# A change to a kernel

A Trainium2 kernel in Tile for eight cores. Each change is traced through the code before it is run; then its result is given, and at the end why.

## The inputs

From the reference program:

~~~python
kernel_name = 'mk_xattn_ffn_d1_seqx_r4_92d52c'
~~~

The reference program's inputs, by name, type and shape, before any split over the cores:

~~~text
x: bfloat16 [16, 256, 512]
ctx_2048: bfloat16 [16, 256, 512]
L0_ffn_W1: bfloat16 [2048, 512]
L0_ffn_W2: bfloat16 [512, 2048]
~~~

## The kernel

This version passes the check below.

~~~python
import numpy as np
from contextlib import ExitStack
import concourse.bass as bass
from concourse import mybir
from concourse.replica_groups import PhysicalAddress, get_dma_mask_from_physical, logical_to_physical_core_id
from concourse.masks import make_identity
F32 = mybir.dt.float32
BF16 = mybir.dt.bfloat16
I16 = mybir.dt.int16
I32 = mybir.dt.int32
ALU = mybir.AluOpType
ACT = mybir.ActivationFunctionType
AX = mybir.AxisListType
P = 128
GROUPS = [list(range(8))]
ALL = ("core_a", "core_b", "hbm")
PSUM = bass.MemoryType.PSUM
def input_shard_spec():
    return {
        "x": (ALL, None, None),
        "ctx_2048": (ALL, None, None),
        "L0_ffn_W1": (ALL, None),
        "L0_ffn_W2": (None, ALL),
    }
REDO = 'res x bs hi_ lo_ av ve r nm xm am ma mb mx qs xi dq xq fl xc z th g ab m gp hm sf sb sp sc rsb hd gi gc dn y'.split()
SAFE = 1e26
SEND = (mybir.EngineType.Pool,)
ORDER = """
c0 x2 c1 x0 c2 x1 c3 w1 x3 w2 wz wu4 wu1 wu18 st0 wu2 ag0 wu23 ve0 wab1 wp10 rs0 vp0 wp11 wc10 ap0 vc0 wp20
wab2 st2 s000 e000 s001 st1 wu22 e001 vp1 ag2 ag1 st3 s002 vp2 e002 ag3 s003 ve vc1 rs vp3 vc2 e003 s010 wc11
ap1 e010 s011 vc3 ap3 e011 pw ap2 s012 own e012 sendp parts s013 e013 s100 tot mw th pv00 lo10 wc20/ACT lo11
hi11 tn11 s101 e100 nr00 hi20 pv01 e101 hi10 s102 tn10 nr01 sendw10 s103 all10 sendw11 e102 lo20/DVE res0 e103
tn20 s110 bs0 e110 s111 sendw20 av0 hi_0 pv10 ve20 e111 ma0 lo_0 all11 r20 s112 s113 nr10 e112 x10/DVE wp21
e113 s200 mb0 mx0 qs0 xi0 dq0 wc21/ACT s201 xq0 all20 pv11 lo21/DVE e200 hi21 fl0 e201 nr11 xc0/ACT s202 s203
tn21 res1 e202 e203 sendw21 lo_1 z00 all21 bs1 av1 th00 pv20 hi_1 ve21 ma1 mb1 x11 r21 nr20 s210 z03 g00 e210
th03 s211 s212 ab00 g03 e211 z01 s213 e212 mx1 dq1 qs1 z02 xi1 e213 xq1 th01 s300 pv21 g01 th02 nr21 s301 e300
fl1 res2 g02 e301 s302 ab01 bs2 s303 xc1/ACT z10 e302 av2 e303 nm2 x12/DVE ve22 ab02 z11 r22 xm2 pv30 th10
ab03 am2 th11 nr30 s310 e310 s311 m10 wu20 mx2 wu21 qs2 g10 gp0 dq2 e311 s312 xi2 wu16 e312 g11 s313 z13
xq2/ACT hm0 sf0 fl2 e313 sb0 rsb0 sp0 ab10 xc2/ACT sc0 z12 gi03/DVE gi01/Pool pv31 gi00 th13 th12 gc00 gi02
g13 nr31 dn000 bad gc03 res3 gc02/DVE gc01 flagp g12 flag bs3 dn001 branch x13 av3 nm3 ve23 dn002 xm3 r23 ab11
am3 z20 mx3 dq3 qs3 xi3 xq3/ACT ab12 g20 ab13 z21 m11 ab20 fl3 xc3/ACT gp1 hm1 dn003 sf1 sb1 g21 sp1 rsb1 hd1
sc1 z31 gi11 gi13 gi10 gc10 z30 gc11/ACT ab21 gi12 gc13/ACT hd0 dn100 gc12 m12 g30 y00 g31 gp2 ab30 dn101 hm2
ys00 ab31 z32 yr00 sf2 sb2 sp2 rsb2 gi23 g32 z33 ab32 g33 hd2 dn102 gi20 ab33 gc20/ACT out00 dn103 m13 gc23
dn200 gi21 gc21 gi22 gc22/Pool y10 gp3 hm3 ys10 dn201 sf3 sb3 rsb3 yr10 hd3 sp3 gi30 dn202 gc30/Pool gi33
gc33/Pool dn203 gi31 gc31/Pool gi32 dn300 gc32/Pool y20 out10 dn301 ys20 yr20 dn302 dn303 y30 dn310 ys30 dn311
yr30 dn312 dn313 y31 out20 ys31 yr31 out30 out31
""".split()
class Plan:
    INIT = {"ACT": 2.95, "Pool": 2.1}
    def __init__(self, slots):
        self.ops, self.slots, self.done = {}, slots, []
    def pending(self, name):
        return any(name in o["frees"] and n not in self.done for n, o in self.ops.items())
    def add(self, name, eng, dur, deps, fn, alloc=None, frees=(), bias=0.0, alts={}):
        assert name not in self.ops, name
        self.ops[name] = dict(
            name=name, eng=eng, dur=dur, deps=list(deps), fn=fn, alloc=alloc, frees=list(frees), bias=bias, alts=alts
        )
    def run(self):
        order = [n.split("/") for n in ORDER]
        for n, *eng in order:
            if eng:
                assert eng[0] in self.ops[n]["alts"]
                self.ops[n]["eng"] = eng[0]
        names = [n for n, *_ in order]
        assert sorted(names) == sorted(n for n in self.ops if n in names or not n.startswith("wu"))
        for n in names:
            assert all(d in self.done for d in self.ops[n]["deps"]), n
            self.done.append(n)
            self.ops[n]["fn"]()
class Kernel:
    def __init__(self, tc, ins, outs, es):
        self.tc, self.nc = tc, tc.nc
        self.x, self.ctx, self.w1, self.w2 = ins["x"], ins["ctx_2048"], ins["L0_ffn_W1"], ins["L0_ffn_W2"]
        self.out = outs[0]
        pool = lambda name, bufs, **kw: es.enter_context(tc.tile_pool(name=name, bufs=bufs, **kw))
        self.const = pool("const", 1)
        self.work = pool("work", 2)
        self.small = pool("small", 4)
        self.quad = pool("quad", 4)
        self.ps = {tag: pool("ps_" + tag, 2, space=PSUM) for tag in "saf"}
        self.v = {}
    def eng(self, name):
        return getattr(self.nc, {"DVE": "vector", "Pool": "gpsimd", "ACT": "scalar"}[self.plan.ops[name]["eng"]])
    def copy(self, name, out, in_):
        e = self.eng(name)
        (e.copy if e is self.nc.scalar else e.tensor_copy)(out, in_)
    def c(self, name, shape, dt):
        if self.redo:
            return self.v[name]
        t = self.const.tile(shape, dt, name=name)
        self.v[name] = t
        return t
    def w(self, name, shape, dt, tag):
        if self.redo and self.plan.pending(name):
            return self.v[name]
        tag = "r" + tag if self.redo else tag
        pool = self.quad if tag.endswith("gp") else self.work
        t = pool.tile(shape, dt, tag=tag, name=name)
        self.v[name] = t
        return t
    def s(self, name, n=1, dt=F32):
        if self.redo:
            return self.v[name]
        t = self.const.tile([P, n], dt, name=name)
        self.v[name] = t
        return t
    def p(self, name, shape, dt, tag):
        if self.redo and self.plan.pending(name):
            return self.v[name]
        tag = "s" if self.redo else tag
        t = self.ps[tag].tile(shape, dt, tag=tag, name=name)
        self.v[name] = t
        return t
    def send(self, dst, src, key, pattern="R p f -> S p R f"):
        recv = self.cc.sems[self.sent]
        self.sent += 1
        inc = self.cc.remote_dma_broadcast_einops(dst, src, remote_sem=recv, repeat=pattern)
        self.cc.wait_inc(recv, inc, acquire=[dst])
    def gather(self, every, mine, rows):
        nc, recv = self.nc, self.cc.sems[self.sent]
        self.sent += 1
        for arm in self.tc.SwitchCoreId([mybir.EngineType.Pool, mybir.EngineType.SP]):
            rank = arm.logical % 8
            phys = [logical_to_physical_core_id(arm.logical - rank + r, arm.node_id_4) for r in range(8)]
            masks = [get_dma_mask_from_physical(p, phys[0]) for p in phys]
            if rank:
                to = PhysicalAddress.from_phys(phys[0])
                self.cc.remote_dma(
                    every[:, rank],
                    mine,
                    remote_sem=recv,
                    pid=to.pnc,
                    routing_id=to.rid,
                    dma_engine_mask=masks[rank],
                )
            else:
                self.cc.wait_inc(recv, sum(m.bit_count() for m in masks[1:]), acquire=[every])
                nc.sync.dma_start(out=rows[:, 0], in_=mine)
                nc.sync.dma_start(out=rows[:, 1:8], in_=every[:, 1:8])
    def load(self):
        nc, c = self.nc, self.c
        xr = self.x[:, :, :].rearrange("b (u p) m -> p (b u) m", p=P)
        cr = self.ctx[:, :, :].rearrange("b (u p) m -> p (b u) m", p=P)
        self.xall = c("xall", [P, 4, 512], BF16)
        self.xs = [self.xall[:, t] for t in range(4)]
        self.call = c("call", [P, 4, 512], BF16)
        self.cs = [self.call[:, t] for t in range(4)]
        w1t, w2t = c("w1t", [P, 2, 512], BF16), c("w2t", [P, 4, 256], BF16)
        nc.sync.dma_start(out=self.xs[0], in_=xr[:, 0])
        nc.scalar.dma_start(out=w1t[:], in_=self.w1[:, :].rearrange("(j p) d -> p j d", p=P))
        nc.sync.dma_start(out=self.cs[0], in_=cr[:, 0])
        nc.scalar.dma_start(out=w2t[:], in_=self.w2[:, :].rearrange("(k p) f -> p k f", p=P))
        for t in range(1, 4):
            nc.sync.dma_start(out=self.xs[t], in_=xr[:, t])
        for t in range(1, 4):
            nc.sync.dma_start(out=self.cs[t], in_=cr[:, t])
        self.yall = [c(f"yall{t}", [P, 8, 512], BF16) for t in range(4)]
        self.fill = c("fill", [P, 512], BF16)
        nc.vector.memset(self.fill[:].bitcast(F32), 1.0)
        half = self.half = c("half", [P, 4], F32)
        nc.gpsimd.memset(half[:], -0.5)
        warm = c("warm", [P, 2], F32)
        nc.scalar.activation(warm[:, 0:1], half[:, 0:1], ACT.Exp)
        idf = c("idf", [P, P], F32)
        make_identity(nc, idf[:])
        self.idb = c("idb", [P, P], BF16)
        nc.vector.tensor_copy(self.idb[:], idf[:])
        self.ones = c("ones", [P, P], F32)
        nc.vector.memset(self.ones[:], 1.0)
        self.rd = c("rd", [P, 8, 8], F32)
        self.mv = c("mv", [P, 4, 2], F32)
        self.ve = c("ve", [P, 4], F32)
        self.rs = c("rs", [P, 4], F32)
        self.qall = c("qall", [P, 4, 512], BF16)
        self.qn = [self.qall[:, t] for t in range(4)]
        self.vt = [c(f"vt{t}", [P, 4, 4, 33], BF16) for t in range(4)]
        self.at = [c(f"at{t}", [P, 4, P], BF16) for t in range(4)]
        self.x1 = [c(f"xx{t}", [P, 512], F32) for t in range(4)]
        self.xqt = [c(f"xqt{t}", [P, 4, P], BF16) for t in range(4)]
        self.g = 2 * [c(f"g{t}", [P, 16, P], BF16) for t in range(2)]
        self.gf = 2 * [c(f"gf{t}", [P, 16, P], BF16) for t in range(2)]
        for t in range(4):
            nc.gpsimd.memset(self.vt[t][:, :, :, 32:33], 1.0)
        self.parts = c("parts", [P, 8, 2], F32)
        self.all1 = c("all1", [P, 8, 1024], BF16)
        self.all2 = c("all2", [P, 8, 1024], BF16)
    def plan_norm1(self, t):
        nc, add = self.nc, self.plan.add
        def st():
            nc.vector.bn_stats(self.s(f"st{t}", 6)[:], self.xs[t])
        def ag():
            nc.vector.bn_aggr(self.mv[:, t, :], self.v[f"st{t}"][:])
        def ve():
            nc.gpsimd.tensor_scalar(self.ve[:, t : t + 1], self.mv[:, t, 1:2], 1e-5, None, ALU.add)
        def rs():
            nc.gpsimd.tensor_tensor(self.rs[:, t : t + 1], self.ve[:, t : t + 1], self.half[:, 0:1], ALU.pow)
        def ves():
            nc.gpsimd.tensor_scalar(self.ve[:, 1:4], self.mv[:, 1:4, 1], 1e-5, None, ALU.add)
        def rss():
            nc.gpsimd.tensor_tensor(self.rs[:, 1:4], self.ve[:, 1:4], self.half[:, 0:3], ALU.pow)
        def ap():
            nc.vector.tensor_scalar(
                self.qn[t], self.xs[t], self.mv[:, t, 0:1], self.rs[:, t : t + 1], ALU.subtract, ALU.mult
            )
        def vp():
            vp = self.p(f"vp{t}", [P, 512], BF16, "a")
            for c in range(4):
                nc.tensor.transpose(vp[:, c * P : (c + 1) * P], self.cs[t][:, c * P : (c + 1) * P], self.idb[:])
        def vc():
            src = self.v[f"vp{t}"][:].rearrange("p (c h v) -> p c h v", c=4, h=4)
            self.copy(f"vc{t}", self.vt[t][:, :, :, 0:32], src)
        add(f"st{t}", "DVE", 0.6, [f"x{t}"] + (["ap0"] if t else []), st)
        add(f"ag{t}", "DVE", 0.08, [f"st{t}"], ag)
        if t == 0:
            add("ve0", "Pool", 0.18, ["ag0"], ve)
            add("rs0", "Pool", 0.51, ["ve0"], rs)
        if t == 3:
            add("ve", "Pool", 0.18, ["ag1", "ag2", "ag3"], ves)
            add("rs", "Pool", 0.52, ["ve"], rss)
        add(f"ap{t}", "DVE", 0.33, ["rs" if t else "rs0"], ap)
        add(f"vp{t}", "PE", 0.265, [f"c{t}"], vp, alloc="a")
        add(f"vc{t}", "DVE", 0.34, [f"vp{t}"], vc, frees=[f"vp{t}"], alts={"ACT": 0.48})
    def plan_guard(self):
        nc, add = self.nc, self.plan.add
        def bad():
            b, rd = self.c("bad", [P, 2], F32), self.rd[:].rearrange("p a b -> p (a b)")
            junk = self.c("junk", [P, 64], F32)
            for i, (op, limit) in enumerate([(ALU.is_gt, SAFE), (ALU.is_lt, 1.0 / SAFE)]):
                nc.vector.tensor_scalar(junk[:], rd, limit, None, op)
                nc.vector.tensor_reduce(b[:, i : i + 1], junk[:], AX.X, ALU.max)
        def fl():
            f = self.p("flagp", [1, 1], F32, "a")
            for i in range(2):
                nc.tensor.matmul(f[:], self.v["bad"][:, i : i + 1], self.ones[:, 0:1], start=i == 0, stop=i == 1)
        def fc():
            nc.vector.tensor_copy(self.c("flag", [1, 1], I32)[:], self.v["flagp"][:])
        def br():
            flag = self.nc.values_load(self.v["flag"][0:1, 0:1])
            with self.tc.If(flag > 0, preferred_fallthrough_block=False, name="guard"):
                self.safe_attention()
        add("bad", "DVE", 0.6, [f"nr{t}{pr}" for t in range(4) for pr in range(2)], bad)
        add("flagp", "PE", 0.2, ["bad"], fl, alloc="a", bias=8.0)
        add("flag", "DVE", 0.07, ["flagp"], fc, frees=["flagp"])
        add("branch", ("PE", "ACT", "DVE", "Pool"), 0.3, ["flag"], br)
    def safe_attention(self):
        nc, v = self.nc, self.v
        scale = float(1.0 / np.sqrt(32.0))
        buf, used = self.w("fbuf", [P, 4096], BF16, "pexp"), [0]
        def part(n):
            used[0] += n
            return buf[:, used[0] - n : used[0]]
        qn, ct, e, et, qm, am = part(512), part(512), part(512), part(512), part(P), part(P)
        vs = part(528).rearrange("p (c h v) -> p c h v", c=4, h=4)
        at = part(512).rearrange("p (m n) -> p m n", m=4)
        def tile_body(t):
            one = bass.ds(t, 1)
            nc.vector.tensor_copy(qn.unsqueeze(1), self.qall[:, one, :])
            nc.vector.tensor_copy(ct.unsqueeze(1), self.call[:, one, :])
            vp = self.p("fvp", [P, 512], BF16, "s")
            for c in range(4):
                cols = slice(c * P, c * P + P)
                nc.tensor.transpose(vp[:, cols], ct[:, cols], self.idb[:])
            nc.vector.memset(vs[:, :, :, 32:33], 1.0)
            nc.vector.tensor_copy(vs[:, :, :, 0:32], vp[:].rearrange("p (c h v) -> p c h v", c=4, h=4))
            with self.tc.For_i(0, 4) as mc:
                nc.vector.tensor_copy(qm, qn[:, bass.ds(mc * P, P)])
                for j in range(4):
                    rows = slice(32 * j, 32 * j + 32)
                    s = self.p(f"fs{j}", [P, 512], F32, "s")
                    nc.tensor.matmul(s[:], qm[rows, :], ct[rows, :], start=True, stop=True)
                    mx = self.small.tile([P, 1], F32, tag="fmx", name=f"fmx{j}")
                    nc.vector.tensor_reduce(mx[:], s[:], AX.X, ALU.max)
                    nc.vector.tensor_scalar(mx[:], mx[:], -scale, None, ALU.mult)
                    nc.scalar.activation(e, s[:], ACT.Exp, bias=mx[:], scale=scale)
                    ep = self.p(f"fp{j}", [P, 512], BF16, "s")
                    for c in range(4):
                        nc.tensor.transpose(ep[:, c * P : (c + 1) * P], e[:, c * P : (c + 1) * P], self.idb[:])
                    nc.vector.tensor_copy(et, ep[:])
                    o = self.p(f"fo{j}", [P, 33], F32, "s")
                    for c in range(4):
                        nc.tensor.matmul(o[:], et[:, c * P : (c + 1) * P], vs[:, c, j, :], start=c == 0, stop=c == 3)
                    rd = self.small.tile([P, 1], F32, tag="frd", name=f"frd{j}")
                    nc.vector.reciprocal(rd[:], o[:, 32:33])
                    nc.vector.tensor_scalar(am[:, rows], o[:, 0:32], rd[:], None, ALU.mult)
                nc.vector.tensor_copy(at[:, bass.ds(mc, 1), :], am.unsqueeze(1))
            xp = self.p("fx", [P, 512], BF16, "s")
            for mc in range(4):
                nc.tensor.transpose(xp[:, mc * P : (mc + 1) * P], at[:, mc, :], self.idb[:])
            nc.vector.tensor_tensor(self.xall[:, one, :], self.xall[:, one, :], xp[:].unsqueeze(1), ALU.add)
        with self.tc.For_i(0, 4) as t:
            tile_body(t)
        for t in range(4):
            nc.vector.memset(self.at[t][:], 0.0)
        self.redo = True
        for name in list(self.plan.done):
            if name.rstrip("0123456789") in REDO:
                self.plan.ops[name]["fn"]()
        self.redo = False
    def plan_weights(self):
        nc, add, v = self.nc, self.plan.add, self.v
        flat = lambda w: v[f"w{w}t"][:].rearrange("p a b -> p (a b)")
        def ab(w):
            def go():
                if w == 1:
                    self.c("part", [P, 2], F32)
                nc.scalar.activation(
                    self.w(f"junk{w}", [P, 1024], BF16, "ab8")[:], flat(w), ACT.Abs, accum_out=v["part"][:, w - 1 : w]
                )
            return go
        def pw():
            nc.tensor.matmul(self.p("pw", [P, 2], F32, "f")[:], self.ones[:], v["part"][:], start=True, stop=True)
        def own():
            nc.vector.tensor_copy(self.c("own", [P, 2], F32)[:], v["pw"][:])
        def sendp():
            self.send(self.parts[:], v["own"][:], "parts")
        def tot():
            nc.vector.tensor_reduce(self.s("tot", 2)[:], self.parts[:].rearrange("p r f -> p f r"), AX.X, ALU.add)
        def mw():
            self.mw = self.s("mw", 2)
            nc.vector.tensor_scalar(self.mw[:], v["tot"][:], 1.0 / (2048 * 512), 1e-5, ALU.mult, ALU.max)
        def th():
            nc.vector.tensor_scalar(self.s("th", 2)[:], self.mw[:], 0.5, None, ALU.mult)
            nc.vector.tensor_scalar(self.s("nth", 2)[:], self.mw[:], -0.5, None, ALU.mult)
        def tp(w, h):
            def go():
                pt = self.p(f"wp{w}{h}", [P, 512], BF16, "f")
                src = flat(w)
                for k in range(4):
                    o = h * 512 + k * P if w == 1 else k * 256 + h * P
                    nc.tensor.transpose(pt[:, k * P : (k + 1) * P], src[:, o : o + P], self.idb[:])
            return go
        def cp(w, h):
            def go():
                self.copy(f"wc{w}{h}", self.c(f"wc{w}{h}", [P, 512], BF16)[:], v[f"wp{w}{h}"][:])
            return go
        def hi(w, h):
            def go():
                t = self.w(f"hi{w}{h}", [P, 512], BF16, "hi")
                self.eng(f"hi{w}{h}").tensor_scalar(t[:], v[f"wc{w}{h}"][:], v["th"][:, w - 1 : w], None, ALU.is_gt)
            return go
        def lo(w, h):
            def go():
                t = self.w(f"lo{w}{h}", [P, 512], BF16, "lo")
                self.eng(f"lo{w}{h}").tensor_scalar(t[:], v[f"wc{w}{h}"][:], v["nth"][:, w - 1 : w], None, ALU.is_lt)
            return go
        def tn(w, h):
            def go():
                t = self.c(f"mine{w}{h}", [P, 512], BF16)
                self.eng(f"tn{w}{h}").tensor_tensor(t[:], v[f"hi{w}{h}"][:], v[f"lo{w}{h}"][:], ALU.subtract)
            return go
        def sw(w, h):
            def go():
                every = (self.all1, self.all2)[w - 1]
                self.send(every[:, :, h * 512 : h * 512 + 512], v[f"mine{w}{h}"][:], f"all{w}{h}")
            return go
        add("wab1", "ACT", 1.04, ["w1"], ab(1))
        add("wab2", "ACT", 1.04, ["w2", "wab1"], ab(2))
        add("pw", "PE", 0.1, ["wab1", "wab2"], pw, alloc="f")
        add("own", "DVE", 0.07, ["pw"], own, frees=["pw"])
        add("sendp", "Pool", 0.1, ["own"], sendp)
        add("parts", "DMA", 0.6, ["sendp"], lambda: None)
        add("tot", "DVE", 0.09, ["parts"], tot)
        add("mw", "DVE", 0.07, ["tot"], mw)
        add("th", "DVE", 0.14, ["mw"], th)
        last = "sendp"
        for w in (1, 2):
            for h in range(2):
                n = f"{w}{h}"
                add("wp" + n, "PE", 0.265, [f"w{w}"], tp(w, h), alloc="f")
                add("wc" + n, "DVE", 0.33, ["wp" + n], cp(w, h), frees=["wp" + n], alts={"ACT": 0.48})
                eng, d1, d2 = ("DVE", 0.26, 0.33) if w == 1 else ("Pool", 1.53, 1.1)
                add("hi" + n, eng, d1, ["wc" + n, "th"], hi(w, h), alloc="hi", alts={} if w == 1 else {"DVE": 0.26})
                add("lo" + n, eng, d1, ["wc" + n, "th"], lo(w, h), alloc="lo", alts={} if w == 1 else {"DVE": 0.26})
                add("tn" + n, eng, d2, ["hi" + n, "lo" + n], tn(w, h), frees=["hi" + n, "lo" + n], alts={} if w == 1 else {"DVE": 0.33})
                add("sendw" + n, "Pool", 0.1, ["tn" + n, last], sw(w, h), bias=40.0 if w == 1 else 0.0)
                add("all" + n, "DMA", 3.2, ["sendw" + n], lambda: None)
                last = "sendw" + n
    def plan_attention(self, t):
        nc, add, v = self.nc, self.plan.add, self.v
        def sc(pr, c):
            def go():
                s = self.p(f"s{t}{pr}{c}", [P, 2, 512], F32, "s")
                for i in range(2):
                    rows = slice(32 * (pr * 2 + i), 32 * (pr * 2 + i) + 32)
                    nc.tensor.matmul(
                        s[:, i, :],
                        self.cs[t][rows, c * P : (c + 1) * P],
                        self.qn[t][rows, :],
                        start=True,
                        stop=True,
                    )
            return go
        def ex(pr, c):
            def go():
                if c == 0:
                    self.w(f"pexp{t}{pr}", [P, 4, 2, 512], BF16, "pexp")
                nc.scalar.activation(
                    v[f"pexp{t}{pr}"][:, c], v[f"s{t}{pr}{c}"][:], ACT.Exp, scale=float(1.0 / np.sqrt(32.0))
                )
            return go
        def pv(pr):
            def go():
                pv = self.p(f"pv{t}{pr}", [P, 2, 4, 33], F32, "a")
                pexp = v[f"pexp{t}{pr}"]
                for i in range(2):
                    for mc in range(4):
                        for c in range(4):
                            nc.tensor.matmul(
                                pv[:, i, mc, :],
                                pexp[:, c, i, mc * P : (mc + 1) * P],
                                self.vt[t][:, c, pr * 2 + i, :],
                                start=c == 0,
                                stop=c == 3,
                            )
            return go
        def nr(pr):
            def go():
                pv = v[f"pv{t}{pr}"]
                rd = self.rd[:, 2 * t + pr].rearrange("p (i m o) -> p i m o", i=2, o=1)
                nc.vector.reciprocal(rd, pv[:, :, :, 32:33])
                nc.vector.tensor_tensor(
                    self.at[t][:].rearrange("p m (i c) -> p i m c", c=32)[:, pr * 2 : pr * 2 + 2],
                    pv[:, :, :, 0:32],
                    rd.to_broadcast([P, 2, 4, 32]),
                    ALU.mult,
                )
            return go
        for pr in range(2):
            for c in range(4):
                n = f"{t}{pr}{c}"
                add("s" + n, "PE", 0.3, [f"ap{t}", f"c{t}"] + self.last_s, sc(pr, c), alloc="s")
                add("e" + n, "ACT", 0.91, ["s" + n] + self.last_e, ex(pr, c), alloc=None if c else "pexp", frees=["s" + n])
                self.last_s, self.last_e = ["s" + n], ["e" + n]
            add(f"pv{t}{pr}", "PE", 0.8, [f"e{t}{pr}3", f"vc{t}"], pv(pr), alloc="a", frees=[f"e{t}{pr}0"])
            add(f"nr{t}{pr}", "DVE", 0.6, [f"pv{t}{pr}"], nr(pr), frees=[f"pv{t}{pr}"])
    def plan_quant1(self, t):
        nc, add, v = self.nc, self.plan.add, self.v
        def res():
            x1p, at = self.p(f"res{t}", [P, 512], F32, "a"), self.at[t]
            nc.tensor.matmul(x1p[:], self.idb[:], self.xs[t], start=True, stop=False, skip_group_check=True)
            for mc in range(4):
                nc.tensor.matmul(
                    x1p[:, mc * P : (mc + 1) * P], at[:, mc, :], self.idb[:], start=False, stop=mc == 3, skip_group_check=True
                )
        def x1():
            self.copy(f"x1{t}", self.x1[t][:], v[f"res{t}"][:])
        def st():
            nc.vector.bn_stats(self.s(f"bs{t}", 6)[:], v[f"res{t}"][:])
        def hi():
            nc.vector.tensor_reduce(self.s(f"hi_{t}")[:], v[f"res{t}"][:], AX.X, ALU.max)
        def lo():
            nc.vector.tensor_reduce(self.s(f"lo_{t}")[:], v[f"res{t}"][:], AX.X, ALU.min)
        def ag():
            nc.vector.bn_aggr(self.s(f"mv2{t}", 2)[:], v[f"bs{t}"][:])
        def ve():
            nc.gpsimd.tensor_scalar(self.s(f"ve2{t}")[:], v[f"mv2{t}"][:, 1:2], 1e-5, None, ALU.add)
        def r2():
            nc.gpsimd.tensor_tensor(self.s(f"r2{t}")[:], v[f"ve2{t}"][:], self.half[:, 0:1], ALU.pow)
        def ma():
            nc.vector.tensor_scalar(
                self.s(f"ma{t}")[:], v[f"hi_{t}"][:], v[f"mv2{t}"][:, 0:1], 1.0 / 127.0, ALU.subtract, ALU.mult
            )
        def mb():
            nc.vector.tensor_scalar(
                self.s(f"mb{t}")[:], v[f"lo_{t}"][:], v[f"mv2{t}"][:, 0:1], -1.0 / 127.0, ALU.subtract, ALU.mult
            )
        def nm():
            nc.vector.tensor_scalar(self.s(f"nm{t}")[:], v[f"mv2{t}"][:, 0:1], -1.0, None, ALU.mult)
        def xm():
            nc.scalar.activation(
                self.w(f"xm{t}", [P, 512], F32, "xm")[:], v[f"res{t}"][:], ACT.Identity, bias=v[f"nm{t}"][:]
            )
        def am():
            nc.vector.tensor_reduce(
                self.s(f"am{t}")[:], v[f"xm{t}"][:], AX.X, ALU.max, apply_absolute_value=True
            )
        def mx2():
            nc.vector.tensor_scalar(self.s(f"mx{t}")[:], v[f"am{t}"][:], 1.0 / 127.0, floor, ALU.mult, ALU.max)
        def xi2():
            nc.vector.tensor_scalar(self.w(f"xi{t}", [P, 512], I16, "xi")[:], v[f"xm{t}"][:], v[f"qs{t}"][:], None, ALU.mult)
        floor = float(1e-5 * np.sqrt(1e-5) / 127.0)
        def mx():
            nc.vector.tensor_scalar(self.s(f"mx{t}")[:], v[f"ma{t}"][:], v[f"mb{t}"][:], floor, ALU.max, ALU.max)
        def qs():
            nc.vector.reciprocal(self.s(f"qs{t}")[:], v[f"mx{t}"][:])
        def xi():
            nc.vector.tensor_scalar(
                self.w(f"xi{t}", [P, 512], I16, "xi")[:], self.x1[t][:], v[f"mv2{t}"][:, 0:1], v[f"qs{t}"][:], ALU.subtract, ALU.mult
            )
        def dq():
            nc.gpsimd.tensor_scalar(
                self.s(f"dq{t}")[:], v[f"mx{t}"][:], v[f"r2{t}"][:], self.mw[:, 0:1], ALU.mult, ALU.mult
            )
        def xq():
            o, i, d = self.w(f"xq{t}", [P, 512], BF16, "xq")[:], v[f"xi{t}"][:], v[f"dq{t}"][:]
            if self.eng(f"xq{t}") is nc.scalar:
                nc.scalar.activation(o, i, ACT.Copy, scale=d)
            else:
                nc.vector.tensor_scalar(o, i, d, None, ALU.mult)
        def fl():
            pt = self.p(f"fl{t}", [P, 512], BF16, "a")
            for k in range(4):
                nc.tensor.transpose(pt[:, k * P : (k + 1) * P], v[f"xq{t}"][:, k * P : (k + 1) * P], self.idb[:])
        def xc():
            self.copy(f"xc{t}", self.xqt[t][:], v[f"fl{t}"][:].rearrange("p (k n) -> p k n", k=4))
        add(f"res{t}", "PE", 0.53, [f"nr{t}0", f"nr{t}1"], res, alloc="a")
        late = t >= 2
        last = [f"bs{t}"] if late else [f"lo_{t}", f"hi_{t}", f"bs{t}"]
        add(f"x1{t}", "ACT", 0.48, last, x1, frees=[f"res{t}"], alts={"DVE": 0.6})
        add(f"bs{t}", "DVE", 0.6, [f"res{t}"], st, frees=[f"res{t}"])
        if not late:
            add(f"hi_{t}", "DVE", 0.6, [f"res{t}"], hi, frees=[f"res{t}"])
            add(f"lo_{t}", "DVE", 0.6, [f"res{t}"], lo, frees=[f"res{t}"])
        add(f"av{t}", "DVE", 0.08, [f"bs{t}"], ag)
        add(f"ve2{t}", "Pool", 0.18, [f"av{t}"], ve)
        add(f"r2{t}", "Pool", 0.51, [f"ve2{t}"], r2)
        if late:
            add(f"nm{t}", "DVE", 0.07, [f"av{t}"], nm)
            add(f"xm{t}", "ACT", 0.48, [f"nm{t}", f"res{t}"], xm, alloc="xm", frees=[f"res{t}"])
            add(f"am{t}", "DVE", 0.6, [f"xm{t}"], am)
            add(f"mx{t}", "DVE", 0.13, [f"am{t}"], mx2)
        else:
            add(f"ma{t}", "DVE", 0.13, [f"hi_{t}", f"av{t}"], ma)
            add(f"mb{t}", "DVE", 0.13, [f"lo_{t}", f"av{t}"], mb)
            add(f"mx{t}", "DVE", 0.13, [f"ma{t}", f"mb{t}"], mx)
        add(f"qs{t}", "DVE", 0.08, [f"mx{t}"], qs)
        if late:
            add(f"xi{t}", "DVE", 0.46, [f"qs{t}"], xi2, alloc="xi", frees=[f"xm{t}"])
        else:
            add(f"xi{t}", "DVE", 0.46, [f"qs{t}", f"x1{t}"], xi, alloc="xi")
        add(f"dq{t}", "Pool", 0.32, [f"mx{t}", f"r2{t}", "mw"], dq)
        add(f"xq{t}", "DVE", 0.27, [f"xi{t}", f"dq{t}"], xq, alloc="xq", frees=[f"xi{t}"], alts={"ACT": 0.48})
        add(f"fl{t}", "PE", 0.265, [f"xq{t}"], fl, alloc="a", frees=[f"xq{t}"])
        add(f"xc{t}", "DVE", 0.34, [f"fl{t}"], xc, frees=[f"fl{t}"], alts={"ACT": 0.48}, bias=(30.0, 20.0, 10.0, 0.0)[t])
    def plan_ffn(self, t):
        nc, add, v = self.nc, self.plan.add, self.v
        late = t >= 2
        n = 8 if t == 2 else 4
        parts = 16 // n
        g, gf = self.g[t], self.gf[t]
        gain = 1.0 if late else 0.5
        place = ("DVE", "ACT", "DVE", "ACT") if late else ("DVE", "Pool", "Pool", "Pool")
        def up(q):
            def go():
                z = self.p(f"z{t}{q}", [P, n, P], F32, "s" if late else "f")
                for i in range(n):
                    f = q * n + i
                    r, j = f % 8, f // 8
                    for k in range(4):
                        o = j * 512 + k * P
                        nc.tensor.matmul(z[:, i, :], self.all1[:, r, o : o + P], self.xqt[t][:, k, :], start=k == 0, stop=k == 3)
            return go
        def tanh(q):
            def go():
                nc.scalar.activation(self.w(f"th{t}{q}", [P, n, P], F32, "tanh")[:], v[f"z{t}{q}"][:], ACT.Tanh, scale=0.5)
            return go
        def gg(q):
            def go():
                nc.vector.scalar_tensor_tensor(
                    g[:, q * n : q * n + n], v[f"th{t}{q}"][:], 1.0, v[f"z{t}{q}"][:], ALU.add, ALU.mult
                )
            return go
        def silu(q):
            def go():
                nc.scalar.activation(g[:, q * n : q * n + n], v[f"z{t}{q}"][:], ACT.Silu)
            return go
        def ab(q):
            def go():
                rn = self.c(f"run{t}", [P, 4, P], BF16) if q == 0 else v[f"run{t}"]
                a = self.w(f"ab{t}{q}", [P, n, P], BF16, f"ab{n}") if n == 8 or q else rn
                nc.vector.tensor_scalar(a[:].bitcast(I16), g[:, q * n : q * n + n].bitcast(I16), 0x7FFF, None, ALU.bitwise_and)
                if n == 8:
                    b = self.w(f"af{t}{q}", [P, 4, P], BF16, "af") if q else rn
                    nc.vector.tensor_tensor(b[:], a[:, 0:4], a[:, 4:8], ALU.max)
                    a = b
                if q:
                    nc.vector.tensor_tensor(rn[:], rn[:], a[:], ALU.max)
            return go
        def m1():
            run = v[f"run{t}"]
            m2 = self.w(f"m2{t}", [P, 2, P], BF16, "m2")
            nc.vector.tensor_tensor(m2[:], run[:, 0:2], run[:, 2:4], ALU.max)
            nc.vector.scalar_tensor_tensor(
                self.c(f"m1{t}", [P, P], BF16)[:], m2[:, 0], 1e-5 / gain, m2[:, 1], ALU.max, ALU.max
            )
        def gp():
            nc.tensor.transpose(self.p(f"gp{t}", [P, P], BF16, "a")[:], v[f"m1{t}"][:], self.idb[:])
        def hm():
            nc.vector.tensor_reduce(self.s(f"hm{t}")[:], v[f"gp{t}"][:], AX.X, ALU.max)
        def sf():
            nc.vector.reciprocal(self.s(f"sf{t}")[:], v[f"hm{t}"][:])
        def sb():
            nc.vector.tensor_scalar(self.s(f"sb{t}", 1, BF16)[:], v[f"sf{t}"][:], 127.0, None, ALU.mult)
        def sp():
            nc.tensor.transpose(self.p(f"sp{t}", [P, P], BF16, "a")[:], v[f"sb{t}"][:].to_broadcast([P, P]), self.idb[:])
        def rsb():
            nc.vector.reciprocal(self.s(f"rsb{t}")[:], v[f"sb{t}"][:])
        def hd():
            nc.vector.tensor_scalar(self.s(f"hd{t}")[:], v[f"rsb{t}"][:], self.mw[:, 1:2], gain, ALU.mult, ALU.mult)
        def sc():
            nc.vector.tensor_copy(self.c(f"sc{t}", [P, P], BF16)[:], v[f"sp{t}"][:])
        def gi(q):
            def go():
                i = self.w(f"gi{t}{q}", [P, 4, P], I16, "gi" if late else "gp")
                self.eng(f"gi{t}{q}").tensor_tensor(
                    i[:],
                    g[:, q * 4 : q * 4 + 4],
                    v[f"sp{t}" if late else f"sc{t}"][:].unsqueeze(1).to_broadcast([P, 4, P]),
                    ALU.mult,
                )
            return go
        def gc(q):
            def go():
                self.copy(f"gc{t}{q}", gf[:, q * 4 : q * 4 + 4], v[f"gi{t}{q}"][:])
            return go
        halves = 2 if t == 3 else 1
        width = 512 // halves
        def dn(h, q):
            def go():
                if q == 0:
                    self.p(f"dn{t}{h}0", [P, width], F32, "f")
                for f in range(q * 4, q * 4 + 4):
                    r, j = f % 8, f // 8
                    nc.tensor.matmul(
                        v[f"dn{t}{h}0"][:],
                        gf[:, f, :],
                        self.all2[:, r, j * 512 + h * width : j * 512 + h * width + width],
                        start=f == 0,
                        stop=f == 15,
                        skip_group_check=True,
                    )
            return go
        def y(h):
            def go():
                nc.vector.scalar_tensor_tensor(
                    self.c(f"y{t}{h}", [P, width], BF16)[:],
                    v[f"dn{t}{h}0"][:],
                    v[f"hd{t}"][:],
                    self.x1[t][:, h * width : (h + 1) * width],
                    ALU.mult,
                    ALU.add,
                )
            return go
        def ys(h):
            def go():
                o = self.out[:, :, :].rearrange("(r b) (u p) m -> p b u r m", b=2, p=P)
                cols = slice(h * width, (h + 1) * width)
                self.gather(self.yall[t][:, :, cols], v[f"y{t}{h}"][:], o[:, t // 2, t % 2, :, cols])
            return go
        for q in range(parts):
            base = [f"all1{q * 2 // parts}", f"xc{t}"] + (["e313", "branch"] if late else [])
            add(f"z{t}{q}", "PE", 0.066 * n * 4, base, up(q), alloc="s" if late else "f")
            if late:
                add(f"g{t}{q}", "ACT", 0.12 * n, [f"z{t}{q}", "x13"] + ([f"g{t}0"] if q else []), silu(q), alloc=None if q else f"g{t % 2}", frees=[f"z{t}{q}"])
            else:
                add(f"th{t}{q}", "ACT", 0.48, [f"z{t}{q}"], tanh(q), alloc="tanh")
                add(f"g{t}{q}", "DVE", 0.61, [f"th{t}{q}"] + ([f"g{t}0"] if q else []), gg(q), alloc=None if q else f"g{t % 2}", frees=[f"z{t}{q}", f"th{t}{q}"])
            add(f"ab{t}{q}", "DVE", 0.95 if n == 8 else 0.55, [f"g{t}{q}"] + ([f"ab{t}{q-1}"] if q else []), ab(q))
        add(f"m1{t}", "DVE", 0.4, [f"ab{t}{parts-1}"], m1)
        add(f"gp{t}", "PE", 0.1, [f"m1{t}"], gp, alloc="a")
        add(f"hm{t}", "DVE", 0.2, [f"gp{t}"], hm, frees=[f"gp{t}"])
        add(f"sf{t}", "DVE", 0.08, [f"hm{t}"], sf)
        add(f"sb{t}", "DVE", 0.07, [f"sf{t}"], sb)
        add(f"sp{t}", "PE", 0.1, [f"sb{t}"], sp, alloc="a")
        add(f"rsb{t}", "DVE", 0.07, [f"sb{t}"], rsb)
        add(f"hd{t}", "DVE", 0.13, [f"rsb{t}", "mw"], hd)
        for q in range(4):
            if q == 0 and not late:
                add(f"sc{t}", "DVE", 0.13, [f"sp{t}"], sc, frees=[f"sp{t}"])
            if not late:
                add(f"gi{t}{q}", *(("Pool", 1.11) if q >= 2 else ("DVE", 0.33)), [f"sc{t}"], gi(q), alloc="gp", frees=[f"g{t}0"], alts={"Pool": 1.11, "DVE": 0.33})
            else:
                add(f"gi{t}{q}", "DVE", 0.33, [f"sp{t}"], gi(q), alloc="gi", frees=[f"sp{t}", f"g{t}0"])
            lengths = {"DVE": 0.2, "Pool": 0.55, "ACT": 0.48}
            deps = [f"gi{t}{q}"] + ([f"gc{t}0"] if q else [])
            add(f"gc{t}{q}", place[q], lengths[place[q]], deps, gc(q), alloc=None if q else f"gf{t % 2}", frees=[f"gi{t}{q}"], alts=lengths)
        for h in range(halves):
            for q in range(4):
                deps = [f"gc{t}{q}", f"all2{q // 2}"] + ([f"dn{t}{h}{q-1}"] if q else [f"dn{t}{h-1}3"] if h else [])
                add(f"dn{t}{h}{q}", "PE", 1.05 / halves, deps, dn(h, q), alloc="f" if q == 0 else None, frees=[f"gc{t}0"])
            add(f"y{t}{h}", "DVE", 0.66 / halves, [f"dn{t}{h}3", f"hd{t}"], y(h), frees=[f"dn{t}{h}0"])
            order = ["sendw21"] if t == 0 else [f"ys{t-1}0"] if h == 0 else [f"ys{t}{h-1}"]
            if t > 0 and h == 0:
                order = [f"ys{t-1}0"]
            add(f"ys{t}{h}", "Pool", 0.1, [f"y{t}{h}", "branch"] + order, ys(h))
            add(f"yr{t}{h}", f"NET{t}{h}", 3.1, [f"ys{t}{h}"], lambda: None)
            add(f"out{t}{h}", "DMA", 2.9 / halves, [f"yr{t}{h}"], lambda: None, bias=5.0 * (3 - t))
    def plan_warm(self):
        def wu(i):
            def go():
                w = self.ps["a"].tile([P, 512], F32, tag="a", name=f"wu{i}")
                self.nc.tensor.matmul(w[:], self.fill[:, 0:P], self.fill[:], start=True, stop=True)
            return go
        for i in range(24):
            self.plan.add(f"wu{i}", "PE", 0.263, ["wz"], wu(i), alloc="a", frees=[f"wu{i}"])
    def build(self):
        self.plan = plan = Plan({"s": 2, "a": 2, "f": 2, "pexp": 2, "xi": 2, "hi": 2, "lo": 2, "xq": 2, "tanh": 2, "gi": 2, "gp": 4, "xm": 2, "g0": 1, "g1": 1, "gf0": 1, "gf1": 1})
        for i, (n, d) in enumerate(
            [("wz", 0.6), ("x0", 2.2), ("w1", 3.1), ("c0", 3.55), ("w2", 4.3), ("x1", 4.75), ("x2", 5.15), ("x3", 5.5), ("c1", 5.95), ("c2", 6.35), ("c3", 6.75)]
        ):
            plan.add(n, "LD" + n, d, [], lambda: None)
        self.plan_warm()
        for t in range(4):
            self.plan_norm1(t)
        self.plan_guard()
        self.plan_weights()
        for t in range(4):
            self.plan_attention(t)
        for t in range(4):
            self.plan_quant1(t)
            self.plan_ffn(t)
        return plan
    def run(self):
        self.redo = False
        self.load()
        self.last_s, self.last_e, self.sent = [], [], 0
        plan = self.build()
        E = mybir.EngineType
        outs = [self.parts[:], self.all1[:], self.all2[:]] + [y[:] for y in self.yall]
        with self.tc.collective(replica_groups=GROUPS, shared_outs=outs, sems=10) as self.cc:
            with self.tc.manual_schedule(engines={E.PE, E.Activation, E.DVE, E.Pool}):
                plan.run()
def kernel(tc, ins, outs):
    with ExitStack() as es:
        Kernel(tc, ins, outs, es).run()
~~~

## The check

Each version is built for the chip and then run in the instruction-level simulator with its race detector on. The run must end, and the outputs must be finite and agree with the reference within bounds. A version can fail by a data race, a semaphore race, a deadlock, NaN or inf, wrong values, a read of memory that it has not written, or a refusal by the build. The simulator fills memory that was never written with NaN and refuses most reads of bytes that still belong to an earlier tile. Tile gives a tile its slot at its first write; tiles of one tag take their slots in the order in which the code first writes them, while other ready work may be reordered; a deadlock over slots is found when the kernel is built.

## Change 1, to the kernel above

~~~diff
--- before.py
+++ after.py
@@ -544,6 +544,16 @@
         def up(q):
             def go():
                 z = self.p(f"z{t}{q}", [P, n, P], F32, "s" if late else "f")
+                if self.redo:
+                    o = q // 2 * 512
+                    with self.tc.For_i(0, n) as i:
+                        w = self.work.tile([P, 512], BF16, tag="rw", name=f"rw{t}{q}")
+                        nc.vector.tensor_copy(w[:].unsqueeze(1), self.all1[:, bass.ds(i + q % 2 * 4, 1), o : o + 512])
+                        zi = self.ps["s"].tile([P, P], F32, tag="s", name=f"zi{t}{q}")
+                        for k in range(4):
+                            nc.tensor.matmul(zi[:], w[:, k * P : k * P + P], self.xqt[t][:, k, :], start=k == 0, stop=k == 3)
+                        nc.vector.tensor_copy(z[:, bass.ds(i, 1), :], zi[:].unsqueeze(1))
+                    return
                 for i in range(n):
                     f = q * n + i
                     r, j = f % 8, f // 8
~~~

### Trace

1. The diff has one hunk, in `up(q)`. When `self.redo` is set:
 - a `For_i(0, n)` loop copies one rank's 512 columns of `all1` into `w` (`[P, 512]` BF16, SBUF tag `rw`, pool `work`, 2 slots);
 - four matmuls go into a new PSUM tile `zi` (`[P, P]` F32, pool `ps_s`, tag `"s"`);
 - DVE copies `zi` into `z[:, i]`, and the branch returns early.
 The unrolled path for `redo` False is unchanged.

2. When does the branch run? `safe_attention` sets `self.redo = True` and replays the names in `plan.done` whose stem is in `REDO`. "z" is there. Before `branch`, `ORDER` holds z00, z03, z01, z02, z10, z11, z13, z12, so t is 0 or 1 and n is 4. The `tc.If` body is traced on every build, whatever the flag holds at run time.

3. Are the indices right? Originally f = 4q+i, r = f%8, j = f//8.
 - q=0: i=0..3 gives r=0..3, j=0; new r = i, o = 0.
 - q=1, i=2: f=6, r=6, j=0; new r = 2+4, o = 0.
 - q=3, i=3: f=15, r=7, j=1; new r = 7, o = 512.
 All agree. The last read ends at column 1024 of 1024.

4. Are the operands legal? `w[:].unsqueeze(1)` is `[P,1,512]`, as is the slice of `all1`. `w[:, k*P:k*P+P]` is a 128-column BF16 stationary operand. `zi` is 512 bytes per partition, inside one bank. DVE reads PSUM `zi` and writes PSUM `z` as F32, a 4-byte write with one PSUM tensor input, which the Trainium skill's PSUM page permits. `all1` was filled by the sends, awaited before the first z.

5. SBUF space: const comes to about 142,176 bytes, the small pool 256, work 59,392, quad 8,192, together 210,016. `rw` adds 2 × 1024, giving 212,064 against 208 KiB = 212,992, the usable size that the Trainium skill's SBUF page gives approximately. By this count it fits, narrowly. In PSUM, `ps_s` is two slots of 4 KiB, `a` and `f` two of 2 KiB each: 8 banks, unchanged, since `zi` joins tag `"s"`.

6. Who holds the two `"s"` slots? During redo `p()` does `tag = "s" if self.redo else tag` for each new tile, so the new res, fl, z and gp tiles all share them. `pending` is false for res1 and z00, since every op that frees them is in `done`; each therefore becomes a new tile.

7. The replay around z00, from `ORDER` filtered by `REDO`: `fl0`, `xc0`, `res1`, `lo_1`, `z00`, `bs1`, `av1`, `th00`, `hi_1`, ..., `x11`, ..., `z03`, `g00`. The tile `res1` is written by its matmuls and still read by `bs1`, `hi_1` and `x11`, all after z00. It holds one slot throughout z00.

8. Old path at z00: res1 in one slot, z00 in the other, two of two. After x11, res1's slot goes to z03 while z00 awaits g00, again two.

9. New path at z00, trip i=0: `zi` is first written by the k=0 matmul and takes the second slot. Then `nc.vector.tensor_copy(z[:, bass.ds(i, 1), :], zi[:].unsqueeze(1))` is the first write of z00, so z00 needs a slot there, while that same instruction reads `zi`. Three tiles are live: res1, zi, z00. There are two slots.

10. Could a slot free early? `zi` is released only after the copy, which waits for z00's slot. `res1` is released only after `x11`, which the code issues after the loop, and the engines are listed in `manual_schedule`. A later instruction cannot enter the loop body ahead of this copy. The wait is circular.

11. Would z03 meet it too? z00 is live until `g00`, which reads `v["z00"]` after z03. With `zi` and z03 that again makes three. Trips 1 to 3 never arise. z being first written inside a loop and read outside is also new, but the printed lines leave that handling out.

12. Weighing: index, operand and space checks close, the space one by a thin margin. The slot cycle at z00 holds on every schedule and appears while the guard's body is scheduled, whether or not the flag would be taken. The forecast is a deadlock over the PSUM tag `"s"`, found at the build.

Verdict before the run: it deadlocks (chance of passing: 4 in 100).

### Result

The version deadlocked.

~~~text
concourse.bass_interp.DeadlockException: Deadlock detected!
Tile zi00_1276 (needed by I-1262, BassTileLoopBlock from kernel.py::549) is waiting for a slot of tag 's' of pool 'ps_s' (bufs=2); only 1 of that tag's slots is held (by res1_1254), but this control-flow block can't start until as many are free as its body uses.
If the tiles on a line above must be live at the same time, raise bufs= for their tag or give some of them another tag.
Core 0, ins I-1282, InstBNStats from kernel.py::449 deadlocked waiting for instruction I-1262, BassTileLoopBlock from kernel.py::549 to start in instruction I-1282
Core 0, ins I-1283, InstBNStatsAggregate from kernel.py::455 deadlocked waiting for instruction I-1282, InstBNStats from kernel.py::449 to complete in instruction I-1283
Core 0, ins I-1285, InstActivation from kernel.py::566 deadlocked waiting for instruction I-1281, InstTensorCopy from kernel.py::555 to complete in instruction I-1285
Core 0, ins I-1285, InstActivation from kernel.py::566 deadlocked waiting for instruction I-1262, BassTileLoopBlock from kernel.py::549 to start in instruction I-1285
Core 0, ins I-1285, InstActivation from kernel.py::566 deadlocked waiting for instruction I-1277, InstMatmult from kernel.py::554 to start in instruction I-1285
Core 0, ins I-1286, InstTensorReduce from kernel.py::451 deadlocked waiting for instruction I-1283, InstBNStatsAggregate from kernel.py::455 to start in instruction I-1286
Core 0, ins I-1286, InstTensorReduce from kernel.py::451 deadlocked waiting for instruction I-1282, InstBNStats from kernel.py::449 to start in instruction I-1286
Core 0, ins I-1287, InstTensorScalarPtr from kernel.py::457 deadlocked waiting for instruction I-1283, InstBNStatsAggregate from kernel.py::455 to complete in instruction I-1287
Core 0, ins I-1287, InstTensorScalarPtr from kernel.py::457 deadlocked waiting for instruction I-1262, BassTileLoopBlock from kernel.py::549 to start in instruction I-1287
[cut]
~~~

## Trying a fix

Step 9 found it: `zi00_1276` and `z00` need both `ps_s` slots while `res1_1254` holds one, so loop `I-1262` cannot start. The loop must need one slot. The replay at `z11` has the same slip: `res2`, `z10` hold both, and `xm2` comes after the loop.

~~~diff
--- before.py
+++ after.py
@@ -35,5 +35,5 @@
 tn21 res1 e202 e203 sendw21 lo_1 z00 all21 bs1 av1 th00 pv20 hi_1 ve21 ma1 mb1 x11 r21 nr20 s210 z03 g00 e210
 th03 s211 s212 ab00 g03 e211 z01 s213 e212 mx1 dq1 qs1 z02 xi1 e213 xq1 th01 s300 pv21 g01 th02 nr21 s301 e300
-fl1 res2 g02 e301 s302 ab01 bs2 s303 xc1/ACT z10 e302 av2 e303 nm2 x12/DVE ve22 ab02 z11 r22 xm2 pv30 th10
+fl1 res2 g02 e301 s302 ab01 bs2 s303 xc1/ACT z10 e302 av2 e303 nm2 x12/DVE ve22 ab02 r22 xm2 z11 pv30 th10
 ab03 am2 th11 nr30 s310 e310 s311 m10 wu20 mx2 wu21 qs2 g10 gp0 dq2 e311 s312 xi2 wu16 e312 g11 s313 z13
 xq2/ACT hm0 sf0 fl2 e313 sb0 rsb0 sp0 ab10 xc2/ACT sc0 z12 gi03/DVE gi01/Pool pv31 gi00 th13 th12 gc00 gi02
@@ -544,14 +544,15 @@
         def up(q):
             def go():
-                z = self.p(f"z{t}{q}", [P, n, P], F32, "s" if late else "f")
+                z = self.p(f"z{t}{q}", [P, 2 * n if self.redo else n, P], F32, "s" if late else "f")
                 if self.redo:
                     o = q // 2 * 512
+                    nc.vector.memset(z[:], 0.0)
                     with self.tc.For_i(0, n) as i:
                         w = self.work.tile([P, 512], BF16, tag="rw", name=f"rw{t}{q}")
                         nc.vector.tensor_copy(w[:].unsqueeze(1), self.all1[:, bass.ds(i + q % 2 * 4, 1), o : o + 512])
-                        zi = self.ps["s"].tile([P, P], F32, tag="s", name=f"zi{t}{q}")
                         for k in range(4):
-                            nc.tensor.matmul(zi[:], w[:, k * P : k * P + P], self.xqt[t][:, k, :], start=k == 0, stop=k == 3)
-                        nc.vector.tensor_copy(z[:, bass.ds(i, 1), :], zi[:].unsqueeze(1))
+                            nc.tensor.matmul(z[:, n, :], w[:, k * P : k * P + P], self.xqt[t][:, k, :], start=k == 0, stop=k == 3)
+                        nc.vector.tensor_copy(z[:, bass.ds(i, 1), :], z[:, n : n + 1, :])
+                    self.v[f"z{t}{q}"] = z[:, 0:n]
                     return
                 for i in range(n):
~~~

The sums now use the second bank of the same 4 KiB slot, which the memset takes before the loop; readers get the first four blocks. PSUM and SBUF totals do not grow. At each replayed z, earlier code leaves one slot free: `xm2` now precedes `z11`, and outside the replay no engine's own order changes. Risks are the thin SBUF margin and the tracking of one tile read and written under a register offset. A pass is more likely than not. Chance of passing: 77 in 100.

The patched version was refused by the build.

~~~text
(TensorTensor: I-1010)Source Kernel "test_kernel:timed_kernel"File "kernel.py",line 617 [ERROR] [NCC_EBIR028] Integer TensorTensor operation mult requires matching dtypes for all operands, got in0=bfloat16 in1=bfloat16 out=int16 - All operands of an integer TensorTensor operation on Pool must have the same dtype. Shift operations are the exception where in1 (shift amount) must be uint32.
~~~

### A second try, on top of the first

The first try's deadlock no longer shows; the message is now a refusal in code that neither the change nor that patch touches. Counted in the patched file, line 617 is the `tensor_tensor` of `gi`: `ALU.mult` of a BF16 slice of `g` by BF16 `sc{t}`, into an I16 tile. That matches in0=bfloat16, in1=bfloat16, out=int16. The refused engine is Pool, and `I-1010` names one such instruction. Five sites have that form: `gi01` by `/Pool` in `ORDER`, and `gi02`, `gi12`, `gi13` by the default for `q >= 2`, with `gi03` escaping only by `/DVE`. Why the first kernel got past this is not shown. The same operation already stands on DVE at `gi00`, so a repair moves all of them there, leaving dtypes and values alone.

~~~diff
--- before.py
+++ after.py
@@ -37,5 +37,5 @@
 fl1 res2 g02 e301 s302 ab01 bs2 s303 xc1/ACT z10 e302 av2 e303 nm2 x12/DVE ve22 ab02 r22 xm2 z11 pv30 th10
 ab03 am2 th11 nr30 s310 e310 s311 m10 wu20 mx2 wu21 qs2 g10 gp0 dq2 e311 s312 xi2 wu16 e312 g11 s313 z13
-xq2/ACT hm0 sf0 fl2 e313 sb0 rsb0 sp0 ab10 xc2/ACT sc0 z12 gi03/DVE gi01/Pool pv31 gi00 th13 th12 gc00 gi02
+xq2/ACT hm0 sf0 fl2 e313 sb0 rsb0 sp0 ab10 xc2/ACT sc0 z12 gi03/DVE gi01 pv31 gi00 th13 th12 gc00 gi02
 g13 nr31 dn000 bad gc03 res3 gc02/DVE gc01 flagp g12 flag bs3 dn001 branch x13 av3 nm3 ve23 dn002 xm3 r23 ab11
 am3 z20 mx3 dq3 qs3 xi3 xq3/ACT ab12 g20 ab13 z21 m11 ab20 fl3 xc3/ACT gp1 hm1 dn003 sf1 sb1 g21 sp1 rsb1 hd1
@@ -681,5 +681,5 @@
                 add(f"sc{t}", "DVE", 0.13, [f"sp{t}"], sc, frees=[f"sp{t}"])
             if not late:
-                add(f"gi{t}{q}", *(("Pool", 1.11) if q >= 2 else ("DVE", 0.33)), [f"sc{t}"], gi(q), alloc="gp", frees=[f"g{t}0"], alts={"Pool": 1.11, "DVE": 0.33})
+                add(f"gi{t}{q}", "DVE", 0.33, [f"sc{t}"], gi(q), alloc="gp", frees=[f"g{t}0"], alts={"DVE": 0.33})
             else:
                 add(f"gi{t}{q}", "DVE", 0.33, [f"sp{t}"], gi(q), alloc="gi", frees=[f"sp{t}", f"g{t}0"])
~~~

After the edit no `gi` multiply runs on Pool, so the refused form is gone. Sizes do not change. Tag `gp` has 4 slots, and the four `gc0` copies precede `gi11` in `ORDER`, so each slot wait still points to earlier code and no cycle arises. The risks are a further refusal behind this one, for instance of a register offset in the new loops, and rounding if DVE converts to I16 otherwise. Chance of passing: 66 in 100.

The patched version passed the check.

The pass confirms that the two tries together clear the slot cycle and the refusal; the patched version was not run on a chip. It is a cure and keeps the loop. The memset, the `ORDER` move and each `gi` move were not tested alone. It gives up running four `gi` multiplies on Pool beside DVE. "Five sites have that form" is false: `gi01`, `gi02`, `gi12` and `gi13` ran on Pool, and `gi03` did not.

## Why change 1 failed

A loop block starts only when as many slots of a tag are free, or already held by tiles that its body uses, as its body uses (never more than `bufs`), and readers issued after the block cannot free them. The passing kernel also replays `z00` beside `res1`, but its straight-line `up` first writes one tile, and `xm2` can still run while `z11` waits for a slot. The loop took away both protections.

In the patched version the memset takes the slot of `z` before the loop, and the sums use its second bank, so the body first writes no tile of tag `'s'`. Placing `xm2` before `z11` lets the slot of `res2` come free first.

The second rule: the build can refuse an integer multiply of two tensors on Pool when its operands do not all share one dtype. The `gi` lines are as in the first kernel, which is given as passing; the runs do not explain that difference.

On a chip. The build stops while the instructions are being ordered, so no program exists and nothing reaches a chip.

The trace in hindsight. Steps 6 and 7 and the count of three tiles in step 9 decided it: shared tag, `res1` held past z00, and a body that adds two more tiles to two slots.

- Step 9 is false at "takes the second slot". The message says only 1 slot is held, by `res1`, and the block has not started.
- Step 10 is false at "which waits for z00's slot". The message names `zi00` as the waiting tile, and the copy never runs.

Step 10's circle through `x11` stands. Step 5's sums recount to 212,064 bytes of about 208 KiB.

Step 11's second place, z03 before `g00`, is likely the same fault (not run); without `zi`, z00 and z03 fit in two slots. Step 11 did not look as far as z11. Its open doubt, z first written inside a loop and read outside, is not tested by the patched version, whose memset writes z before the loop. The trace did not foresee the refusal of `gi` on Pool.

To carry over. When straight-line code becomes a Tile loop or another control-flow block, count, per tag, the slots that its body uses (never more than `bufs`), and check that all of them can be free, or already held by tiles that its body uses, before the block starts, without help from readers issued after it.
